# A change to a kernel

A Trainium2 kernel in Tile. Each change is traced through the code before it is run; then its result is given, and at the end why.

## The inputs

The reference program's inputs, by name, type and shape:

~~~text
x: float32 [8, 512, 256]
ctx_768: float32 [8, 64, 192]
mask_BxS2_bk0: bool [8, 64]
mask_BxS_bf1: bool [8, 512]
mask_BxS2_bf1: bool [8, 64]
L0_xattn_W_q: float32 [256, 512]
L0_xattn_W_k: float32 [192, 512]
L0_xattn_W_v: float32 [192, 512]
L0_xattn_W_o: float32 [512, 256]
L0_xattn_b_o: float32 [256]
L0_ffn_expert_sel: float32 [16, 256]
L0_ffn_keys: float32 [16, 256, 64]
L0_ffn_values: float32 [16, 64, 256]
L0_ffn_route_scale: float32 [1]
L1_xattn_Wq: float32 [256, 128]
L1_xattn_Wk: float32 [192, 128]
L1_xattn_Wv: float32 [192, 256]
L1_xattn_W_film_in: float32 [256, 512]
L1_xattn_b_film_in: float32 [512]
L1_xattn_W_film_out: float32 [256, 512]
L1_xattn_b_film_out: float32 [512]
L1_xattn_g_norm_in: float32 [256]
L1_xattn_b_norm_in: float32 [256]
L1_xattn_g_norm_out: float32 [256]
L1_xattn_b_norm_out: float32 [256]
L1_xattn_g_ffn: float32 [256]
L1_xattn_b_ffn: float32 [256]
L1_xattn_W1: float32 [256, 1024]
L1_xattn_b1: float32 [1024]
L1_xattn_W2: float32 [1024, 256]
L1_xattn_b2: float32 [256]
L1_xattn_log_dt: float32 [256]
L1_xattn_A_re: float32 [256, 64]
L1_xattn_A_im: float32 [256, 64]
L1_xattn_C_re: float32 [256, 64]
L1_xattn_C_im: float32 [256, 64]
L1_xattn_D_skip: float32 [256]
L1_xattn_mod_gate: float32 []
L1_ffn_gate_w: float32 [8, 256]
L1_ffn_ln_gamma: float32 [256]
L1_ffn_ln_beta: float32 [256]
L1_ffn_fc1s: float32 [8, 1024, 256]
L1_ffn_b1s: float32 [8, 1024]
L1_ffn_fc2s: float32 [8, 256, 1024]
L1_ffn_b2s: float32 [8, 256]
~~~

## The kernel

This version passes the check below. Parts that the changes do not touch are left out, as marked.

~~~python
import math
from types import SimpleNamespace
from contextlib import ExitStack
import concourse.bass as bass
import concourse.tile as tile
from concourse import mybir
from concourse._compat import with_exitstack
from concourse.masks import make_identity
F32 = mybir.dt.float32
I32 = mybir.dt.int32
U8 = mybir.dt.uint8
F16 = mybir.dt.float16
BF16 = mybir.dt.bfloat16
AF = mybir.ActivationFunctionType
ALU = mybir.AluOpType
AX = mybir.AxisListType
PSUM = bass.MemoryType.PSUM
DRAM = bass.MemoryType.DRAM
P = 128
B, S, D = 8, 512, 256
NT = B * S
TPB = S // P
NTILE = NT // P
SC, DC = 64, 192
H0, H1 = 8, 4
NE0, NE1 = 16, 8
FF = 1024
NF = FF // P
NSTATE = 64
KTOP0 = 4
KTOP1 = 32
CAP = NT // NE1
NQ = CAP // P
ROW = D + NE1
EPS = 1e-5
FMAX = 3.4028234663852886e38
PAD = -1e30
OUT_OF_LIST = 1024.0
TOK_SHIFT = 2048.0
IN_TIME = (0, 1, 3, 2)
SEARCH_ROUNDS = 13
ROUND = 12582912.0
INV2PI = 1.0 / (2.0 * math.pi)
PI_A = 6.28125
PI_B = 2.0 * math.pi - PI_A
SIN_MAX = 3.1415925
LN2_A = 0.693359375
LN2_B = math.log(2.0) - LN2_A
@with_exitstack
def xattn_ffn_two_layers(ctx: ExitStack, tc: tile.TileContext, a: dict, out: bass.AP):
    nc = tc.nc
    def pool(stack, name, bufs=1, **kw):
        return stack.enter_context(tc.tile_pool(name=name, bufs=bufs, **kw))
    const = pool(ctx, "const")
    pt = pool(ctx, "pt", 2, space=PSUM)
    pm = pool(ctx, "pm", 4, space=PSUM)
    po = pool(ctx, "po", 2, space=PSUM)
    small = pool(ctx, "small", 4)
    dram = pool(ctx, "dram", 1, space=DRAM)
    def ps_t():
        return pt.tile([P, 512], F32, name="ps_t")
    def ps_m():
        return pm.tile([P, 512], F32, name="ps_m")
    def ps_o():
        return po.tile([P, 512], F32, name="ps_o")
    def load(p, name, src, shape, dtype=F32, eng=None):
        t = p.tile(shape, dtype, name=name)
        (eng or nc.sync).dma_start(t, src)
        return t
    def spread_row(p, name, src, eng=None):
        return load(p, name, src.partition_broadcast(P), [P, src.shape[0]], F32, eng)
    def bcast(ap, shape):
        return ap.to_broadcast(shape)
    def tiles(b):
        return slice(b * TPB, (b + 1) * TPB)
    xr = a["x"].rearrange("(t p) d -> p t d", p=P)
    outr = out.rearrange("(t p) d -> p t d", p=P)
    mid_x = dram.tile([NT, D], F32, name="mid_x")
    midr = mid_x.rearrange("(t p) d -> p t d", p=P)
    tab = dram.tile([NT, ROW], F32, name="tab")
    tabr = tab.rearrange("(t p) d -> p t d", p=P)
    ident = const.tile([P, P], F32, name="ident")
    make_identity(nc, ident)
    ident_h = const.tile([P, P], BF16, name="ident_h")
    nc.vector.tensor_copy(ident_h, ident)
    mhalf = const.tile([P, 1], F32, name="mhalf")
    nc.gpsimd.memset(mhalf, -0.5)
    Kf = const.tile([P, 12, D], F32, name="Kf")
    scores = const.tile([P, NTILE, NE1], F32, name="scores")
    def key_bias(p, src, name):
        m8 = p.tile([P, B * SC], U8, name=name + "_u8")
        nc.scalar.dma_start(m8, src.partition_broadcast(P))
        mb = p.tile([P, B * SC], F32, name=name)
        nc.vector.tensor_scalar(mb, m8, 1.0, FMAX, ALU.subtract, ALU.mult)
        return mb
    def inv_sqrt(dst, var):
        nc.gpsimd.tensor_scalar(dst, var, EPS, None, ALU.add)
        nc.gpsimd.tensor_tensor(dst, dst, bcast(mhalf, dst.shape), ALU.pow)
    class Norm:
        def __init__(self, name, twice=False):
            self.mv = const.tile([P, NTILE, 2], F32, name="mv_" + name)
            self.rs = const.tile([P, NTILE], F32, name="rs_" + name)
            self.nm = const.tile([P, NTILE], F32, name="nm_" + name)
            self.r2 = const.tile([P, NTILE], F32, name="r2_" + name) if twice else None
        def rows(self, src, t):
            st = small.tile([P, 6], F32, name="bnst")
            nc.vector.bn_stats(st, src)
            nc.vector.bn_aggr(self.mv[:, t, :], st)
        def close(self, b):
            sl = tiles(b)
            inv_sqrt(self.rs[:, sl], self.mv[:, sl, 1])
            nc.vector.scalar_tensor_tensor(
                self.nm[:, sl], self.mv[:, sl, 0], -1.0, self.rs[:, sl], ALU.mult, ALU.mult
            )
            if self.r2 is not None:
                r2 = self.r2[:, sl]
                nc.gpsimd.tensor_tensor(r2, self.rs[:, sl], self.rs[:, sl], ALU.mult)
                nc.gpsimd.tensor_tensor(r2, r2, self.mv[:, sl, 1], ALU.mult)
                inv_sqrt(r2, r2)
        def apply(self, dst, src, t):
            nc.scalar.activation(
                dst, src, AF.Identity, bias=self.nm[:, t : t + 1], scale=self.rs[:, t : t + 1]
            )
    n_a0, n_f0, n_f1, n_out = Norm("a0"), Norm("f0"), Norm("f1"), Norm("out")
    n_a1, n_z = Norm("a1", True), Norm("z", True)
    def transposed(p, rows, name, evict=None):
# ... lines 127 to 131 left out
        dst = p.tile([P, D // P, S], F32, name=name)
# ... lines 133 to 138 left out
    def mm(ps, pairs):
        n = len(pairs)
        for i, (lhsT, rhs) in enumerate(pairs):
            nc.tensor.matmul(ps, lhsT, rhs, start=(i == 0), stop=(i == n - 1))
    def emit(parts):
        due = []
        for i, (g, n, t0, t1) in enumerate(parts):
            due += [(t0 + (t1 - t0) * (k + 0.5) / n, i) for k in range(n)]
        for _, i in sorted(due):
            next(parts[i][0], None)
        for p in parts:
            assert next(p[0], "done") == "done", p
    def two_layers(first, rhs):
        acc = [ps_o() for _ in range(TPB // 2)]
        for f in range(NF):
            h = first(f)
            yield
            for j in range(TPB):
                nc.tensor.matmul(
# ... lines 158 to 162 left out
                )
            yield
        return [v.rearrange("p (i d) -> p i d", i=2) for v in acc]
    eb = pool(ctx, "early_b")
    kblk = eb.tile([P, B, H1, SC], F32, name="kblk")
    nc.gpsimd.memset(kblk, 0.0)
    V1T = eb.tile([P, 2, B * SC], F32, name="V1T")
    sr, sl = ExitStack(), ExitStack()
    fw = pool(sr, "f0_c", side="right")
    xa = pool(sr, "xa", 3, side="right")
    f0t = pool(sr, "f0_t", 2, side="right")
    xs = {}
    def load_x(b):
        xs[b] = xa.tile([P, TPB, D], F32, name="xa")
        nc.sync.dma_start(xs[b], xr[:, tiles(b), :])
    load_x(0)
    cw = pool(sl, "a0_c")
    M0 = cw.tile([P, 2, B, H0, SC], F32, name="M0")
    VO = cw.tile([P, B, H0 // 2, D], F32, name="VO")
    with ExitStack() as s0:
# ... lines 183 to 198 left out
        kT = wp.tile([P, 4, B * SC], F32, name="kT")
        vT = wp.tile([P, 4, B * SC], F32, name="vT")
# ... lines 201 to 211 left out
        for b in range(B):
            for hp in range(2):
                ps = ps_m()
                for g in range(2):
                    for r0 in (0, 64):
                        c = 2 * hp + g
                        mm(
                            ps[r0 : r0 + 64, g * D : (g + 1) * D],
                            [(vT[r0 : r0 + 64, c, b * SC : (b + 1) * SC], wo[r0 : r0 + 64, c, :])],
                        )
                nc.vector.tensor_copy(VO[:, b, 2 * hp : 2 * hp + 2, :], ps.rearrange("p (g d) -> p g d", g=2))
        ps = ps_m()
        mm(ps, [(wk1[:, c, :], ctxT[:, c, :]) for c in range(2)])
        for h in range(H1):
            r = slice(32 * h, 32 * h + 32)
            nc.scalar.copy(kblk[r, :, h, :], ps[r].rearrange("p (b j) -> p b j", b=B))
        for m in range(2):
            ps = ps_m()
            mm(ps, [(wv1[:, c, m * P : (m + 1) * P], ctxT[:, c, :]) for c in range(2)])
            nc.scalar.copy(V1T[:, m, :], ps)
    spread = fw.tile([3 * NE0, NF, P], BF16, name="spread")
    with ExitStack() as st:
        sp_i = pool(st, "f0_i").tile([3 * NE0, FF], I32, name="sp_i")
        nc.gpsimd.iota(sp_i, [[1, NE0], [0, 64]], base=3 * NE0, channel_multiplier=-1)
        nc.vector.tensor_scalar(sp_i, sp_i, NE0 - 1, None, ALU.bitwise_and)
        nc.vector.tensor_scalar(spread.rearrange("p f n -> p (f n)"), sp_i, 0.0, None, ALU.is_equal)
    def conv_kernel(stack):
        kg = pool(stack, "kg")
        shp = [P, D]
        dskip = kg.tile([1, D], F32, name="dskip")
        Kt = kg.tile([P, TPB, D], F32, name="Kt")
        jv = kg.tile([P, 32], F32, name="jv")
        hv = kg.tile([P, 16], F32, name="hv")
        ph = kg.tile([P, 1], F32, name="ph")
        av = kg.tile(shp, F32, name="av")
        bv = kg.tile(shp, F32, name="bv")
        uc = kg.tile(shp, F32, name="uc")
        us = kg.tile(shp, F32, name="us")
        U = kg.tile([P, D // 2, 16], F32, name="U")
        kts = []
        def tt(o, i0, i1, op, eng=nc.vector):
            eng.tensor_tensor(o, i0, i1, op)
        def ts(o, i0, s1, s2, op0, op1=ALU.bypass, eng=nc.vector):
            eng.tensor_scalar(o, i0, s1, s2, op0, op1)
        def reduced(k, w):
            ts(k, w, INV2PI, ROUND, ALU.mult, ALU.add)
            ts(k, k, ROUND, None, ALU.subtract)
            nc.vector.scalar_tensor_tensor(w, k, -PI_A, w, ALU.mult, ALU.add)
            nc.vector.scalar_tensor_tensor(w, k, -PI_B, w, ALU.mult, ALU.add)
            ts(w, w, SIN_MAX, -SIN_MAX, ALU.min, ALU.max)
        def params():
            nc.sync.dma_start(dskip, a["D_skip"].rearrange("(o d) -> o d", o=1))
            nc.gpsimd.iota(jv, [[1, 32]], base=0, channel_multiplier=0, allow_small_or_imprecise_dtypes=True)
            nc.gpsimd.iota(hv, [[32, 16]], base=0, channel_multiplier=0, allow_small_or_imprecise_dtypes=True)
            nc.gpsimd.memset(ph[0:64], math.pi / 2)
            nc.gpsimd.memset(ph[64:128], 0.0)
            with ExitStack() as sp:
                params_in(pool(sp, "kp"))
            kts.append(pool(stack, "kt"))
        def params_in(kp):
            ldt = spread_row(kp, "ldt", a["log_dt"])
            are = load(kp, "are", a["A_re"], shp)
            aim = load(kp, "aim", a["A_im"], shp)
            cre = load(kp, "cre", a["C_re"], shp)
            cim = load(kp, "cim", a["C_im"], shp)
            k, r, p, dt, den, t2 = (kp.tile(shp, F32, name="kp_%d" % i) for i in range(6))
            ki = kp.tile(shp, I32, name="kp_i")
            ts(k, ldt, 1.0 / math.log(2.0), ROUND, ALU.mult, ALU.add)
            ts(k, k, ROUND, None, ALU.subtract)
            ts(k, k, -126.0, 127.0, ALU.max, ALU.min)
            nc.vector.scalar_tensor_tensor(r, k, -LN2_A, ldt, ALU.mult, ALU.add)
            nc.vector.scalar_tensor_tensor(r, k, -LN2_B, r, ALU.mult, ALU.add)
            ts(p, r, 1.0 / 8.0, 1.0, ALU.mult, ALU.add)
            for n in range(7, 0, -1):
                tt(p, p, r, ALU.mult)
                ts(p, p, 1.0 / n, 1.0, ALU.mult, ALU.add)
            ts(ki, k, 127.0, 8388608.0, ALU.add, ALU.mult)
            tt(dt, p, ki.bitcast(F32), ALU.mult)
            tt(av, dt, are, ALU.mult)
            tt(bv, dt, aim, ALU.mult)
            em1, wb, wh = k, r, p
            nc.scalar.activation(em1, av, AF.Tanh, scale=0.5)
            ts(den, em1, -1.0, 1.0, ALU.mult, ALU.add)
            nc.vector.reciprocal(den, den)
            tt(em1, em1, den, ALU.mult)
            ts(em1, em1, 2.0, None, ALU.mult)
            ts(wb, bv, 1.0, None, ALU.mult)
            ts(wh, bv, 0.5, None, ALU.mult)
            reduced(ldt, wb)
            reduced(t2, wh)
            nc.scalar.activation(wb, wb, AF.Sin)
            nc.scalar.activation(wh, wh, AF.Sin)
            q, er, ei = dt, wh, wb
            tt(q, wh, wh, ALU.mult)
            ts(q, q, 2.0, None, ALU.mult)
            ts(er, q, -1.0, 1.0, ALU.mult, ALU.add)
            tt(er, er, em1, ALU.mult)
            tt(er, er, q, ALU.subtract)
            nc.vector.scalar_tensor_tensor(ei, em1, 1.0, wb, ALU.add, ALU.mult)
            nr, ni, t1 = dt, ldt, k
            tt(nr, cre, er, ALU.mult)
            tt(t1, cim, ei, ALU.mult)
            tt(nr, nr, t1, ALU.subtract)
            tt(ni, cre, ei, ALU.mult)
            tt(t1, cim, er, ALU.mult)
            tt(ni, ni, t1, ALU.add)
            tt(t1, are, are, ALU.mult)
            tt(t2, aim, aim, ALU.mult)
            tt(t1, t1, t2, ALU.add)
            nc.vector.reciprocal(den, t1)
            dcr, dci = cre, cim
            tt(dcr, nr, are, ALU.mult)
            tt(t1, ni, aim, ALU.mult)
            tt(dcr, dcr, t1, ALU.add)
            tt(dcr, dcr, den, ALU.mult)
            tt(dci, ni, are, ALU.mult)
            tt(t1, nr, aim, ALU.mult)
            tt(dci, dci, t1, ALU.subtract)
            tt(dci, dci, den, ALU.mult)
            ts(uc[0:64], dcr[0:64], 2.0, None, ALU.mult)
            ts(us[0:64], dci[0:64], -2.0, None, ALU.mult)
            ts(uc[64:128], dci[64:128], -2.0, None, ALU.mult)
            ts(us[64:128], dcr[64:128], -2.0, None, ALU.mult)
        def u_part(c):
            n = 64
            d0 = c * n
            shape = [P, n, 16]
            dsl = slice(d0, d0 + n)
            def per_d(v):
                return bcast(v[:, dsl].unsqueeze(2), shape)
            hb = bcast(hv.unsqueeze(1), shape)
            e = kts[0].tile(shape, F32, name="k_e")
            w = kts[0].tile(shape, F32, name="k_w")
            cs = kts[0].tile(shape, F32, name="k_c")
            tt(e, per_d(av), hb, ALU.mult)
            tt(w, per_d(bv), hb, ALU.mult)
            nc.scalar.activation(e, e, AF.Exp)
            reduced(kts[0].tile(shape, F32, name="k_k"), w)
            nc.scalar.activation(cs, w, AF.Sin, scale=0.5)
            nc.scalar.activation(w, w, AF.Sin)
            tt(cs, cs, cs, ALU.mult)
            ts(cs, cs, -2.0, 1.0, ALU.mult, ALU.add)
            tt(cs, cs, per_d(uc), ALU.mult)
            tt(w, w, per_d(us), ALU.mult)
            tt(cs, cs, w, ALU.add)
            tt(U[:, d0 % (D // 2) : d0 % (D // 2) + n, :], cs, e, ALU.mult)
        def v_part(c):
            n = 32
            d0 = c * n
            shape = [P, n, 32]
            dsl = slice(d0, d0 + n)
            def per_d(v):
                return bcast(v[:, dsl].unsqueeze(2), shape)
            jb = bcast(jv.unsqueeze(1), shape)
            e = kts[0].tile(shape, F32, name="k_e")
            w = kts[0].tile(shape, F32, name="k_w")
            tt(e, per_d(av), jb, ALU.mult)
            tt(w, per_d(bv), jb, ALU.mult)
            ts(w, w, ph, None, ALU.add)
            nc.scalar.activation(e, e, AF.Exp)
            reduced(kts[0].tile(shape, F32, name="k_k"), w)
            nc.scalar.activation(w, w, AF.Sin)
            tt(e, e, w, ALU.mult)
            ps = ps_m()
            for d in range(n):
                mm(ps[0:32, d * 16 : (d + 1) * 16], [(e[:, d, :], U[:, (d0 + d) % (D // 2), :])])
            src = ps[0:32, :].rearrange("p (d a q) -> p q a d", d=32, q=4)
            for q in range(4):
                nc.vector.tensor_copy(Kt[q * 32 : (q + 1) * 32, :, d0 : d0 + n], src[:, q, :, :])
        def transform():
            FW = []
            for j, name in enumerate(("k_e", "k_w", "k_c", "k_k")):
                FW.append(kts[0].tile([P, 1024], F32, name=name))
                nc.sync.dma_start(FW[-1], a["FW"].rearrange("(j p) k -> p j k", p=P)[:, j, :])
            tt(Kt[0:1, 0, :], Kt[0:1, 0, :], dskip, ALU.add)
            for f in range(8):
                ps = ps_m()
                mm(ps[:, :D], [(FW[j][:, f * P : (f + 1) * P], Kt[:, j, :]) for j in range(TPB)])
                nc.scalar.copy(Kf[:, f, :], ps[:, :D])
            nc.vector.tensor_copy(Kf[:, 8:12, :], Kf[:, 0:4, :])
            nc.vector.tensor_copy(Kf[0:1, 8, :], Kf[0:1, 4, :])
            nc.vector.memset(Kf[0:1, 4, :], 0.0)
        steps = [params]
        for half in range(2):
            steps += [lambda c=c: u_part(c) for c in (2 * half, 2 * half + 1)]
            steps += [lambda c=c: v_part(c) for c in range(4 * half, 4 * half + 4)]
        return steps + [transform]
    a0t = pool(sl, "a0_t", 2)
    def attend0(b):
        xb = xs[b]
        for j in range(TPB):
            n_a0.rows(xb[:, j, :], b * TPB + j)
        n_a0.close(b)
        def rows(j):
            xn = a0t.tile([P, D], F32, name="xn")
            n_a0.apply(xn, xb[:, j, :], b * TPB + j)
            nc.gpsimd.tensor_tensor(xb[:, j, :], xb[:, j, :], bo, ALU.add)
            return xn
        yield
        xnT = transposed(a0t, rows, "xnT")
        yield
        def weights(j):
            ps = ps_m()
            mm(
                ps,
                [
                    (xnT[:, k, j * P : (j + 1) * P], M0[:, k, b, :, :].rearrange("p h j -> p (h j)"))
                    for k in range(2)
                ],
            )
            sc = a0t.tile([P, H0, SC], F32, name="sc", bufs=3)
            nc.vector.scalar_tensor_tensor(
                sc,
                ps.rearrange("p (h j) -> p h j", h=H0),
                0.125,
                bcast(mb0[:, b * SC : (b + 1) * SC].unsqueeze(1), [P, H0, SC]),
                ALU.mult,
                ALU.add,
            )
            mx = small.tile([P, H0], F32, name="mx0")
            nc.vector.tensor_reduce(mx, sc, AX.X, ALU.max)
            nc.vector.tensor_tensor(sc, sc, bcast(mx.unsqueeze(2), [P, H0, SC]), ALU.subtract)
            nc.scalar.activation(sc, sc, AF.Exp)
            sm = small.tile([P, H0], F32, name="sm0")
            nc.vector.tensor_reduce(sm, sc, AX.X, ALU.add)
            nc.vector.reciprocal(sm, sm)
            nc.gpsimd.tensor_tensor(sc, sc, bcast(sm.unsqueeze(2), [P, H0, SC]), ALU.mult)
            return sc
        def values(j, sc):
            pe = ps_t()
            scf = sc.rearrange("p h j -> p (h j)")
            for q in range(4):
                nc.tensor.transpose(pe[:, q * P : (q + 1) * P], scf[:, q * P : (q + 1) * P], ident)
            eT = a0t.tile([P, 4, P], F32, name="eT")
            nc.scalar.copy(eT.rearrange("p q t -> p (q t)"), pe)
            ps = ps_m()
            mm(ps[:, :D], [(eT[:, q, :], VO[:, b, q, :]) for q in range(4)])
            nc.vector.tensor_tensor(xb[:, j, :], ps[:, :D], xb[:, j, :], ALU.add)
            n_f0.rows(xb[:, j, :], b * TPB + j)
        scs = {}
        for j in range(TPB + 1):
            if j < TPB:
                scs[j] = weights(j)
                yield
            if j > 0:
                values(j - 1, scs.pop(j - 1))
                yield
        n_f0.close(b)
    routed = {}
    def route0(b):
        xb = xs[b]
        def rows(j):
            xn = f0t.tile([P, D], F32, name="xn")
            n_f0.apply(xn, xb[:, j, :], b * TPB + j)
            return xn
        xnT = transposed(f0t, rows, "xnT")
        yield
        psr = ps_m()
        for j in range(TPB):
# ... lines 471 to 474 left out
        NP = NE0 + 8 - KTOP0
        lg = f0t.tile([P, TPB, NP], F32, name="lg")
        nc.gpsimd.memset(lg[:, :, NE0:NP], PAD)
        nc.vector.tensor_copy(lg[:, :, 0:NE0], psr[:, : TPB * NE0].rearrange("p (j e) -> p j e", j=TPB))
        w = f0t.tile([P, TPB, NE0], F32, name="w")
        nc.scalar.activation(w, lg[:, :, 0:NE0], AF.Sigmoid)
        m8 = f0t.tile([P, TPB, 8], F32, name="m8")
        wrk = f0t.tile([P, TPB, NP], F32, name="wrk")
        for j in range(TPB):
            nc.vector.max(m8[:, j, :], lg[:, j, :])
        nc.vector.memset(m8[:, :, KTOP0:8], PAD)
        for j in range(TPB):
            nc.vector.match_replace(wrk[:, j, :], m8[:, j, :], lg[:, j, :], 2.0 * PAD)
        sel = f0t.tile([P, TPB, NE0], F32, name="sel")
        nc.vector.tensor_tensor(sel, wrk[:, :, 0:NE0], lg[:, :, 0:NE0], ALU.not_equal)
        nc.vector.tensor_tensor(w, w, sel, ALU.mult)
        sm = small.tile([P, TPB], F32, name="sm1")
        nc.vector.tensor_reduce(sm, w, AX.X, ALU.add)
        nc.vector.tensor_scalar(sm, sm, 1e-9, None, ALU.max)
        nc.vector.reciprocal(sm, sm)
        nc.vector.tensor_tensor(w, w, bcast(sm.unsqueeze(2), [P, TPB, NE0]), ALU.mult)
        nc.vector.tensor_scalar(w, w, rsc, None, ALU.mult)
        w3 = f0t.tile([P, TPB, 3, NE0], BF16, name="w3")
        for i in range(3):
            nc.vector.tensor_copy(w3[:, :, i, :], w)
            if i < 2:
                nc.vector.tensor_tensor(w, w, w3[:, :, i, :], ALU.subtract)
        yield
        pw = pt.tile([P, 1024], BF16, name="ps_t")
        for j in range(TPB):
            nc.tensor.transpose(
                pw[: 3 * NE0, j * P : (j + 1) * P], w3[:, j].rearrange("p i e -> p (i e)"), ident_h
            )
        wT = f0t.tile([3 * NE0, S], BF16, name="wT")
        nc.scalar.copy(wT, pw[: 3 * NE0, :S])
        routed[b] = xnT, wT
    def experts0(b):
        xb = xs[b]
        xnT, wT = routed.pop(b)
        def first(f):
            ps = ps_m()
            mm(ps, [(keys[:, k, f * P : (f + 1) * P], xnT[:, k, :]) for k in range(2)])
            wB = ps_m()
            mm(wB, [(spread[:, f, :], wT)])
            h = f0t.tile([P, S], F32, name="hT", bufs=4)
            nc.scalar.activation(h, ps, AF.Relu)
            nc.vector.tensor_tensor(h, h, wB, ALU.mult)
            return h
        for i, acc in enumerate((yield from two_layers(first, vals))):
            pair = xb[:, 2 * i : 2 * i + 2, :]
            nc.vector.tensor_tensor(pair, acc, pair, ALU.add)
            for j in (2 * i, 2 * i + 1):
                n_a1.rows(xb[:, j, :], b * TPB + j)
        n_a1.close(b)
        nc.sync.dma_start(midr[:, tiles(b), :], xb)
    steps = conv_kernel(sl)
    def build():
        for step in steps:
            step()
            yield
    def staged(b):
        load_x(b)
        yield
    ns = SimpleNamespace()
    s2l, s2r, sx = ExitStack(), ExitStack(), ExitStack()
    def convolving():
        sl.close()
        ns.xb_p = pool(sx, "xb", 4)
        ns.xi_p = pool(sx, "xi", 4)
        a1c = ns.a1c = pool(s2l, "a1_c")
        ns.wq1 = load(a1c, "wq1", a["Wq1"].rearrange("(k p) n -> p k n", p=P), [P, 2, P])
        gate = ns.gate = spread_row(a1c, "gate", a["mod_gate"])
        ns.mb1 = key_bias(a1c, a["mask2"], "mb1")
        tm8 = load(a1c, "tm8", a["tmask"], [P, NTILE], U8)
        ns.tm = a1c.tile([P, NTILE], F32, name="tm")
        nc.vector.tensor_scalar(ns.tm, tm8, 1.0 / H1, None, ALU.mult)
        with ExitStack() as st:
            tmp = pool(st, "a1_w")
            gb = [spread_row(tmp, n, a[n]) for n in ("g_in", "b_in")]
            ns.films = {
                "in": film_weights(tmp, "W_fi", "b_fi", "Fin", gb),
                "out": film_weights(tmp, "W_fo", "b_fo", "Fout"),
            }
        ns.FX = load(a1c, "FX", a["FX"].rearrange("(j p) k -> p j k", p=P), [P, 2, 1024])
        ns.a1t = pool(s2l, "a1_t", 2)
        ns.cvt = pool(s2l, "cv_t", 2)
    def dense():
        sr.close()
        late = pool(s2r, "late", side="right")
        ns.IW = load(late, "IW", a["IW"].rearrange("(f p) t -> p f t", p=P), [P, 8, 2 * P])
        ns.w1 = load(late, "w1", a["W1"].rearrange("(k p) n -> p k n", p=P), [P, 2, FF])
        ns.w2 = load(late, "w2", a["W2"].rearrange("(c p) n -> p c n", p=P), [P, NF, D])
        ns.gff = load(late, "gff", a["g_ffn"], [P, 2])
        ns.bff = load(late, "bff", a["b_ffn"], [P, 2])
        ns.b1 = load(late, "b1", a["b1"], [P, NF])
        ns.b2 = spread_row(late, "b2", a["b2"])
        ns.gout = spread_row(late, "gout", a["g_out"])
        ns.bout = spread_row(late, "bout", a["b_out"])
        ns.gwT = load(late, "gwT", a["gwT"].rearrange("(k p) n -> p k n", p=P), [P, 2, NE1])
        ns.f1t = pool(s2r, "f1_t", 2, side="right")
        ns.zt_p = pool(s2r, "z_t", side="right")
    def film_weights(tmp, wname, bname, name, gb=None):
        w = load(ns.a1c, name + "_w", a[wname].rearrange("(k p) n -> p k n", p=P), [P, 2, 2 * D])
        brow = ns.a1c.tile([65, 2 * D], F32, name=name + "_b")
        nc.sync.dma_start(brow[64:65, :], a[bname].rearrange("(o d) -> o d", o=1))
        nc.vector.tensor_scalar(brow[64:65, :], brow[64:65, :], ns.gate[64:65, :], None, ALU.mult)
        nc.vector.tensor_scalar(brow[64:65, :D], brow[64:65, :D], 1.0, None, ALU.add)
        nc.vector.tensor_scalar(w, w, ns.gate, None, ALU.mult)
        if gb is not None:
            for rows, v in ((slice(0, P), w), (slice(64, 65), brow[64:65].unsqueeze(1))):
                n = rows.stop - rows.start
                s, h = v[:, :, :D], v[:, :, D:]
                g, b_ = (bcast(t[rows].unsqueeze(1), [n, v.shape[1], D]) for t in gb)
                t = tmp.tile([P, 2, D], F32, name=name + "_t")[rows, : v.shape[1]]
                nc.vector.tensor_tensor(t, s, b_, ALU.mult)
# ... lines 590 to 592 left out
    def film(which, b):
        w, brow = ns.films[which]
        ps = ps_m()
        mm(ps[0:SC, :], [(V1T[:, k, b * SC : (b + 1) * SC], w[:, k, :]) for k in range(2)])
        F = ns.a1t.tile([65, 2 * D], F32, name="F" + which, bufs=1)
        nc.scalar.copy(F[0:SC, :], ps[0:SC, :])
        nc.gpsimd.tensor_copy(F[64:65, :], brow[64:65, :])
        return F
    xbs, xis, ams = {}, {}, {}
    def attend1(b):
        xb = xbs[b] = ns.xb_p.tile([P, TPB, D], F32, name="xb")
        nc.sync.dma_start(xb, midr[:, tiles(b), :])
        xi = xis[b] = ns.xi_p.tile([P, TPB, D], F32, name="xi")
        def rows(j):
            n_a1.apply(xi[:, j, :], xb[:, j, :], b * TPB + j)
            return xi[:, j, :]
# ... lines 609 to 611 left out
        qT = ns.a1t.tile([P, S], F32, name="qT")
        nc.scalar.copy(qT, psq)
        yield
        am = ns.a1t.tile([P, TPB, SC], F32, name="am")
        scs = []
        for j in range(TPB):
# ... lines 618 to 622 left out
            sc = ns.a1t.tile([P, H1, SC], F32, name="sc1", bufs=5)
# ... lines 624 to 631 left out
            scs.append(sc)
        yield
        for j in range(TPB):
            t = b * TPB + j
            sc = scs[j]
            wrk = ns.a1t.tile([P, H1, SC], F32, name="wrk1", bufs=3)
            top = ns.a1t.tile([P, H1, KTOP1], F32, name="top", bufs=3)
            sm = small.tile([P, H1], F32, name="sm2")
            nmx = small.tile([P, H1], F32, name="nmx")
            for i in range(0, KTOP1, 8):
# ... lines 642 to 646 left out
                if i == 0:
                    nc.vector.tensor_scalar(nmx, top[:, :, 0], -1.0, None, ALU.mult)
                yield
            nc.vector.tensor_tensor(wrk, wrk, sc, ALU.not_equal)
            for h in range(H1):
# ... lines 652 to 659 left out
            nc.vector.tensor_reduce(am[:, j, :], sc.rearrange("p h j -> p j h"), AX.X, ALU.add)
        yield
        Fin = film("in", b)
        pa = ps_t()
        for j in range(TPB):
            nc.tensor.transpose(pa[0:SC, j * P : (j + 1) * P], am[:, j, :], ident)
        amT = ams[b] = ns.a1t.tile([65, S], F32, name="amT")
# ... lines 667 to 677 left out
    def convolve(b):
        xb, xi, amT = xbs[b], xis[b], ams.pop(b)
        Fout = film("out", b)
        fold = [ns.cvt.tile([P, 2, D], F32, name="fold%d" % i, bufs=1) for i in range(2)]
        nc.vector.tensor_tensor(fold[0], xi[:, 0:2, :], xi[:, 2:4, :], ALU.add)
        nc.gpsimd.tensor_tensor(fold[1], xi[:, 0:2, :], xi[:, 2:4, :], ALU.subtract)
        yield
        yf = [None] * 8
        for f in range(4):
            ps = ps_m()
            for c in range(2):
                mm(
                    ps[:, c * D : (c + 1) * D],
                    [
                        (ns.FX[:, h, (4 * c + f) * P : (4 * c + f + 1) * P], fold[(c + f // 2) % 2][:, h, :])
                        for h in range(2)
                    ],
                )
            xf = ps.rearrange("p (c d) -> p c d", c=2)
            for o, (kk, op) in enumerate(((Kf8, ALU.subtract), (KfX, ALU.add))):
                t = ns.cvt.tile([P, 2, D], F32, name="t%d" % o)
                nc.vector.tensor_tensor(t, xf, kk[:, f], ALU.mult)
                y = ns.cvt.tile([P, D], F32, name="yf", bufs=10)
                nc.gpsimd.tensor_tensor(y, t[:, 0, :], t[:, 1, :], op)
                yf[4 * o + f] = y
            yield
        for h in range(2):
            ps = ps_m()
            for i, part in enumerate(((0, 1, 6, 7), (4, 5, 2, 3))):
                mm(ps[:, i * D : (i + 1) * D], [(ns.IW[:, f, h * P : (h + 1) * P], yf[f]) for f in part])
            yield
            even = ns.cvt.tile([P, D], F32, name="even")
            nc.scalar.copy(even, ps[:, :D])
            for j, op in ((h, ALU.add), (h + 2, ALU.subtract)):
                t = b * TPB + j
                yv = ns.cvt.tile([P, D], F32, name="yv")
                nc.vector.tensor_tensor(yv, even, ps[:, D:], op)
                u = ns.cvt.tile([P, D], F32, name="u")
                n_a1.apply(u, xb[:, j, :], t)
                psf = ps_m()
                mm(psf, [(amT[:, j * P : (j + 1) * P], Fout)])
                nc.vector.tensor_tensor(yv, yv, psf[:, :D], ALU.mult)
                nc.vector.tensor_tensor(yv, yv, psf[:, D:], ALU.add)
                nc.gpsimd.tensor_tensor(xi[:, j, :], yv, u, ALU.add)
                n_f1.rows(xi[:, j, :], t)
                yield
        n_f1.close(b)
    def dense1(b):
        xi = xis[b]
        def rows(j):
            hn = ns.f1t.tile([P, D], F32, name="hn")
            n_f1.apply(hn, xi[:, j, :], b * TPB + j)
            nc.gpsimd.tensor_tensor(xi[:, j, :], xi[:, j, :], ns.b2, ALU.add)
            return hn
        def affine(dst, src, k):
            nc.scalar.activation(dst, src, AF.Identity, bias=ns.bff[:, k : k + 1], scale=ns.gff[:, k : k + 1])
        hT = transposed(ns.f1t, rows, "hT1", affine)
        yield
        def first(f):
            ps = ps_m()
            mm(ps, [(ns.w1[:, k, f * P : (f + 1) * P], hT[:, k, :]) for k in range(2)])
            g = ns.f1t.tile([P, S], F32, name="gT", bufs=4)
            nc.scalar.activation(g, ps, AF.Gelu, bias=ns.b1[:, f : f + 1])
            return g
        for i, acc in enumerate((yield from two_layers(first, ns.w2))):
            pair = xi[:, 2 * i : 2 * i + 2, :]
            nc.vector.tensor_tensor(pair, acc, pair, ALU.add)
            for j in (2 * i, 2 * i + 1):
                n_out.rows(xi[:, j, :], b * TPB + j)
        n_out.close(b)
    def settle(b):
        xb, xi = xbs[b], xis[b]
        for j in range(TPB):
            t = b * TPB + j
            r = ns.zt_p.tile([P, D], F32, name="r_out", bufs=2)
            n_out.apply(r, xi[:, j, :], t)
            nc.gpsimd.tensor_tensor(r, r, ns.gout, ALU.mult)
            nc.gpsimd.tensor_tensor(r, r, ns.bout, ALU.add)
            nc.vector.tensor_tensor(xb[:, j, :], xb[:, j, :], r, ALU.add)
            n_z.rows(xb[:, j, :], t)
            yield
        n_z.close(b)
        z = zs[b] = ns.zt_p.tile([P, TPB, D], F32, name="z")
        for j in range(TPB):
            n_z.apply(z[:, j, :], xb[:, j, :], b * TPB + j)
            nc.gpsimd.tensor_tensor(xb[:, j, :], xb[:, j, :], z[:, j, :], ALU.add)
    zs = {}
    def offer(b):
        xis.pop(b)
        xb, z = xbs.pop(b), zs.pop(b)
        zT = transposed(ns.zt_p, lambda j: z[:, j, :], "zT")
        yield
        zt = ns.zt_p.tile([P, TPB, ROW], F32, name="zt")
        for j in range(TPB):
            t = b * TPB + j
            nc.scalar.activation(zt[:, j, :D], z[:, j, :], AF.Identity, scale=n_z.r2[:, t : t + 1])
        ps = ps_m()
        for i, j in enumerate(IN_TIME):
            mm(
                ps[:, i * NE1 : (i + 1) * NE1],
                [(zT[:, k, j * P : (j + 1) * P], ns.gwT[:, k, :]) for k in range(2)],
            )
        sl = tiles(b)
        nc.scalar.activation(scores[:, sl, :], ps[:, : TPB * NE1].rearrange("p (j e) -> p j e", j=TPB), AF.Tanh)
        nc.vector.tensor_scalar(scores[:, sl, :], scores[:, sl, :], 1.0, 0.5, ALU.add, ALU.mult)
        nc.sync.dma_start(outr[:, sl, :], xb)
        nc.gpsimd.tensor_copy(zt[:, 0:2, D:], scores[:, b * TPB : b * TPB + 2, :])
        for i, j in enumerate(IN_TIME[2:]):
            nc.gpsimd.tensor_copy(zt[:, j, D:], scores[:, b * TPB + 2 + i, :])
        nc.sync.dma_start(tabr[:, sl, :], zt)
    def once(action):
        action()
        yield
    T2 = 8.0
    parts = [(build(), len(steps) + 1, 1.2, 7.8)]
    for b in range(B):
        parts += [
            (attend0(b), 11, b, b + 1),
            (route0(b), 3, b + 1.05, b + 1.35),
            (experts0(b), 17, b + 1.5, b + 2.4),
        ]
        if b >= 3:
            parts.append((staged(b), 2, b - 0.55, b - 0.45))
    parts += [(once(convolving), 1, T2, T2), (once(dense), 1, B + 1.45, B + 1.45)]
    for b in range(B):
        t = T2 + b
        parts += [
            (attend1(b), 20, t + 0.05, t + 1),
            (convolve(b), 12, t + 1.2, t + 2.2),
            (dense1(b), 18, t + 2.25, t + 3.25),
            (settle(b), 5, t + 3.3, t + 3.45),
            (offer(b), 3, t + 3.7, t + 3.9),
        ]
    parts.append((once(s2l.close), 1, T2 + B + 1.25, T2 + B + 1.25))
    emit(parts)
    s2r.close()
    sx.close()
    last = pool(ctx, "last")
    gam = load(last, "gam", a["gamma"], [P, 2])
    bet = load(last, "bet", a["beta"], [P, 2])
    bb1 = load(last, "bb1", a["b1s"], [P, NE1 * NF])
    bb2 = last.tile([P, NE1, D], F32, name="bb2")
    nc.sync.dma_start(bb2.rearrange("p e d -> p (e d)"), a["b2s"].partition_broadcast(P))
    iota_a = last.tile([P, P], F16, name="iota_a")
    nc.gpsimd.iota(iota_a, [[1, P]], base=0, channel_multiplier=0, allow_small_or_imprecise_dtypes=True)
    tok = last.tile([P, NTILE], F32, name="tok")
    tok4 = tok.rearrange("p (b i) -> p b i", i=TPB)
    for i, j in enumerate(IN_TIME):
        nc.gpsimd.iota(
            tok4[:, :, i],
            [[S, B]],
            base=j * P - int(TOK_SHIFT),
            channel_multiplier=1,
            allow_small_or_imprecise_dtypes=True,
        )
    ones_h = last.tile([P, P], F16, name="ones_h")
    nc.gpsimd.memset(ones_h, 1.0)
    behind = last.tile([P, P], F16, name="behind")
    nc.gpsimd.memset(behind, -1.0)
    nc.gpsimd.affine_select(
        out=behind, in_=behind, compare_op=ALU.is_ge, fill=0.0, base=0, pattern=[[-1, P]], channel_multiplier=1
    )
    behind_m = last.tile([P, P], F16, name="behind_m")
    nc.gpsimd.memset(behind_m, -1.0)
    nc.gpsimd.affine_select(
        out=behind_m, in_=behind_m, compare_op=ALU.is_ge, fill=0.0, base=0, pattern=[[1, P]], channel_multiplier=-1
    )
    same_i = last.tile([P, P], I32, name="same_i")
    nc.gpsimd.iota(same_i, [[1, P]], base=P, channel_multiplier=-1)
    nc.vector.tensor_scalar(same_i, same_i, NE1 - 1, None, ALU.bitwise_and)
    same = last.tile([P, P], F16, name="same")
    nc.vector.tensor_scalar(same, same_i, 0.0, None, ALU.is_equal)
    third = last.tile([P, 3], F32, name="third")
    nc.gpsimd.iota(third, [[1, 3]], base=1, channel_multiplier=0, allow_small_or_imprecise_dtypes=True)
    step = last.tile([P, SEARCH_ROUNDS, 3], F32, name="step")
    for r in range(SEARCH_ROUNDS):
        nc.vector.tensor_scalar(step[:, r, :], third, 2.0 ** (-1 - 2 * r), None, ALU.mult)
    wpool = pool(ctx, "fc_w", 2)
    def fc_weights(e):
        f1 = wpool.tile([P, 2, FF], F32, name="fc1")
        nc.sync.dma_start(f1, a["fc1T"][e].rearrange("(k p) n -> p k n", p=P))
        f2 = wpool.tile([P, NF, D], F32, name="fc2")
        nc.sync.dma_start(f2, a["fc2T"][e].rearrange("(c p) n -> p c n", p=P))
        return f1, f2
    fcs = {e: fc_weights(e) for e in range(2)}
    scores_f = scores.rearrange("p t e -> p (t e)")
    sT = last.tile([P, 2 * P], F32, name="sT")
# ... lines 865 to 868 left out
    thr = last.tile([P, 1], F32, name="thr")
    nc.vector.memset(thr, 0.0)
    for r in range(SEARCH_ROUNDS):
        cand = small.tile([P, 3], F32, name="cand")
        nc.vector.tensor_scalar(cand, step[:, r, :], thr, None, ALU.add)
        cnt = small.tile([P, 3], F32, name="cnt")
        for i in range(3):
            ge = small.tile([P, 2 * P], F16, name="ge")
# ... lines 877 to 879 left out
        cnt_h = small.tile([P, 3], F16, name="cnt_h")
# ... lines 881 to 883 left out
        ok = small.tile([P, 3], F32, name="ok")
        taken = small.tile([P, 1], F32, name="taken")
        nc.vector.tensor_scalar(ok, pso[:, :3], CAP - 0.5, None, ALU.is_ge, ALU.add, accum_out=taken)
        nc.vector.scalar_tensor_tensor(thr, taken, 2.0 ** (-1 - 2 * r), thr, ALU.mult, ALU.add)
    thr_w = last.tile([P, P], F32, name="thr_w")
# ... lines 889 to 893 left out
    slot = last.tile(shp, F16, name="slot")
    tokq = last.tile([P, NE1, NTILE, NQ], F16, name="tokq")
    with ExitStack() as s7:
        sp = pool(s7, "sel_p")
        cat = sp.tile([P, 2, NE1, NTILE], F16, name="cat")
        tb = sp.tile([P, NE1], F32, name="tb")
# ... lines 900 to 911 left out
        seg = sp.tile([P, 2 * NE1, NTILE], F32, name="seg")
        nc.gpsimd.memset(seg, 1.0)
        nc.gpsimd.memset(seg[:, :, 0:1], 0.0)
        run = sp.tile([P, 2, NE1, NTILE], F32, name="run")
# ... lines 916 to 919 left out
        pos2 = sp.tile([P, 2, NE1, NTILE], F32, name="pos2")
# ... lines 921 to 926 left out
        pos = sp.tile(shp, I32, name="pos")
        nc.vector.scalar_tensor_tensor(pos, pos2[:, 0], OUT_OF_LIST, pos2[:, 1], ALU.add, ALU.add)
        part = sp.tile([P, 2, NE1, NTILE], I32, name="part")
# ... lines 930 to 939 left out
    def listed(e):
        hot = wk2.tile([P, NTILE, P], F16, name="hot")
# ... lines 942 to 949 left out
        idx = wk2.tile([P, NQ], I32, name="idx", bufs=3)
        nc.vector.tensor_scalar(idx, pso[:, :NQ], TOK_SHIFT, None, ALU.add)
        ys = []
        for q in range(NQ):
            y = yp.tile([P, ROW], F32, name="y")
# ... lines 955 to 963 left out
    for e in range(NE1):
# ... lines 965 to 968 left out
        def affine(dst, src, k):
            nc.scalar.activation(dst, src, AF.Identity, bias=bet[:, k : k + 1], scale=gam[:, k : k + 1])
        yT = transposed(wk2, lambda q, ys=ys: ys[q], "yT", affine)
        gT = wk2.tile([P, NF, CAP], F32, name="gT2")
        for f in range(NF):
# ... lines 974 to 977 left out
        for q in range(NQ):
            pso = ps_o()
            mm(pso[:, :D], [(gT[:, f, q * P : (q + 1) * P], f2[:, f, :]) for f in range(NF)])
            o = wk2.tile([P, D], F32, name="o", bufs=2 * NQ)
# ... lines 982 to 992 left out
def _places():
    import numpy as np
    p = np.arange(P)
    return np.concatenate([p, P + p, S - 1 - p, S - P - 1 - p])
# ... lines 997 to 1018 left out
    def c(v):
        return np.ascontiguousarray(v)
    def cols(v):
        return c(v.reshape(-1, P).T)
    def twice(v):
        return c(np.concatenate([v.T, v.T], axis=0))
# ... lines 1025 to 1076 left out
def kernel(**inputs):
    import concourse.bacc as bacc
    from concourse.bass_utils import run_bass_kernel_spmd
    arrays = _layout(inputs)
    nc = bacc.Bacc("TRN2", target_bir_lowering=False, num_devices=1)
    args = {
        n: nc.dram_tensor(f"in_{n}", v.shape, mybir.dt.from_np(v.dtype), kind="ExternalInput").ap()
        for n, v in arrays.items()
    }
    out = nc.dram_tensor("out_0", (NT, D), F32, kind="ExternalOutput").ap()
# ... lines 1087 to 1094 left out
~~~

## The check

Each version is built for the chip and then run in the instruction-level simulator with its race detector on. The run must end, and the outputs must be finite and agree with the reference within bounds. A version can fail by a data race, a semaphore race, a deadlock, NaN or inf, wrong values, a read of memory that it has not written, or a refusal by the build. The simulator fills memory that was never written with NaN and refuses most reads of bytes that still belong to an earlier tile. Tile gives a tile its slot at its first write; tiles of one tag take their slots in the order in which the code first writes them, while other ready work may be reordered; a deadlock over slots is found when the kernel is built.

## Change 1, to the kernel above

~~~diff
--- before.py
+++ after.py
@@ -39,6 +39,7 @@
 TOK_SHIFT = 2048.0
 IN_TIME = (0, 1, 3, 2)
 SEARCH_ROUNDS = 13
+BUILD_STEPS = 159
 ROUND = 12582912.0
 INV2PI = 1.0 / (2.0 * math.pi)
 PI_A = 6.28125
@@ -255,9 +256,13 @@
             eng.tensor_scalar(o, i0, s1, s2, op0, op1)
         def reduced(k, w):
             ts(k, w, INV2PI, ROUND, ALU.mult, ALU.add)
+            yield
             ts(k, k, ROUND, None, ALU.subtract)
+            yield
             nc.vector.scalar_tensor_tensor(w, k, -PI_A, w, ALU.mult, ALU.add)
+            yield
             nc.vector.scalar_tensor_tensor(w, k, -PI_B, w, ALU.mult, ALU.add)
+            yield
             ts(w, w, SIN_MAX, -SIN_MAX, ALU.min, ALU.max)
         def params():
             nc.sync.dma_start(dskip, a["D_skip"].rearrange("(o d) -> o d", o=1))
@@ -266,7 +271,7 @@
             nc.gpsimd.memset(ph[0:64], math.pi / 2)
             nc.gpsimd.memset(ph[64:128], 0.0)
             with ExitStack() as sp:
-                params_in(pool(sp, "kp"))
+                yield from params_in(pool(sp, "kp"))
             kts.append(pool(stack, "kt"))
         def params_in(kp):
             ldt = spread_row(kp, "ldt", a["log_dt"])
@@ -282,13 +287,16 @@
             nc.vector.scalar_tensor_tensor(r, k, -LN2_A, ldt, ALU.mult, ALU.add)
             nc.vector.scalar_tensor_tensor(r, k, -LN2_B, r, ALU.mult, ALU.add)
             ts(p, r, 1.0 / 8.0, 1.0, ALU.mult, ALU.add)
+            yield
             for n in range(7, 0, -1):
                 tt(p, p, r, ALU.mult)
                 ts(p, p, 1.0 / n, 1.0, ALU.mult, ALU.add)
+                yield
             ts(ki, k, 127.0, 8388608.0, ALU.add, ALU.mult)
             tt(dt, p, ki.bitcast(F32), ALU.mult)
             tt(av, dt, are, ALU.mult)
             tt(bv, dt, aim, ALU.mult)
+            yield
             em1, wb, wh = k, r, p
             nc.scalar.activation(em1, av, AF.Tanh, scale=0.5)
             ts(den, em1, -1.0, 1.0, ALU.mult, ALU.add)
@@ -296,41 +304,50 @@
             tt(em1, em1, den, ALU.mult)
             ts(em1, em1, 2.0, None, ALU.mult)
             ts(wb, bv, 1.0, None, ALU.mult)
+            yield
             ts(wh, bv, 0.5, None, ALU.mult)
-            reduced(ldt, wb)
-            reduced(t2, wh)
+            yield from reduced(ldt, wb)
+            yield
+            yield from reduced(t2, wh)
             nc.scalar.activation(wb, wb, AF.Sin)
             nc.scalar.activation(wh, wh, AF.Sin)
             q, er, ei = dt, wh, wb
             tt(q, wh, wh, ALU.mult)
+            yield
             ts(q, q, 2.0, None, ALU.mult)
             ts(er, q, -1.0, 1.0, ALU.mult, ALU.add)
             tt(er, er, em1, ALU.mult)
             tt(er, er, q, ALU.subtract)
+            yield
             nc.vector.scalar_tensor_tensor(ei, em1, 1.0, wb, ALU.add, ALU.mult)
             nr, ni, t1 = dt, ldt, k
             tt(nr, cre, er, ALU.mult)
             tt(t1, cim, ei, ALU.mult)
             tt(nr, nr, t1, ALU.subtract)
             tt(ni, cre, ei, ALU.mult)
+            yield
             tt(t1, cim, er, ALU.mult)
             tt(ni, ni, t1, ALU.add)
             tt(t1, are, are, ALU.mult)
             tt(t2, aim, aim, ALU.mult)
+            yield
             tt(t1, t1, t2, ALU.add)
             nc.vector.reciprocal(den, t1)
             dcr, dci = cre, cim
             tt(dcr, nr, are, ALU.mult)
             tt(t1, ni, aim, ALU.mult)
             tt(dcr, dcr, t1, ALU.add)
+            yield
             tt(dcr, dcr, den, ALU.mult)
             tt(dci, ni, are, ALU.mult)
             tt(t1, nr, aim, ALU.mult)
             tt(dci, dci, t1, ALU.subtract)
+            yield
             tt(dci, dci, den, ALU.mult)
             ts(uc[0:64], dcr[0:64], 2.0, None, ALU.mult)
             ts(us[0:64], dci[0:64], -2.0, None, ALU.mult)
             ts(uc[64:128], dci[64:128], -2.0, None, ALU.mult)
+            yield
             ts(us[64:128], dcr[64:128], -2.0, None, ALU.mult)
         def u_part(c):
             n = 64
@@ -344,17 +361,26 @@
             w = kts[0].tile(shape, F32, name="k_w")
             cs = kts[0].tile(shape, F32, name="k_c")
             tt(e, per_d(av), hb, ALU.mult)
+            yield
             tt(w, per_d(bv), hb, ALU.mult)
+            yield
             nc.scalar.activation(e, e, AF.Exp)
-            reduced(kts[0].tile(shape, F32, name="k_k"), w)
+            yield from reduced(kts[0].tile(shape, F32, name="k_k"), w)
+            yield
             nc.scalar.activation(cs, w, AF.Sin, scale=0.5)
             nc.scalar.activation(w, w, AF.Sin)
             tt(cs, cs, cs, ALU.mult)
+            yield
             ts(cs, cs, -2.0, 1.0, ALU.mult, ALU.add)
+            yield
             tt(cs, cs, per_d(uc), ALU.mult)
+            yield
             tt(w, w, per_d(us), ALU.mult)
+            yield
             tt(cs, cs, w, ALU.add)
+            yield
             tt(U[:, d0 % (D // 2) : d0 % (D // 2) + n, :], cs, e, ALU.mult)
+            yield
         def v_part(c):
             n = 32
             d0 = c * n
@@ -366,12 +392,17 @@
             e = kts[0].tile(shape, F32, name="k_e")
             w = kts[0].tile(shape, F32, name="k_w")
             tt(e, per_d(av), jb, ALU.mult)
+            yield
             tt(w, per_d(bv), jb, ALU.mult)
+            yield
             ts(w, w, ph, None, ALU.add)
+            yield
             nc.scalar.activation(e, e, AF.Exp)
-            reduced(kts[0].tile(shape, F32, name="k_k"), w)
+            yield from reduced(kts[0].tile(shape, F32, name="k_k"), w)
+            yield
             nc.scalar.activation(w, w, AF.Sin)
             tt(e, e, w, ALU.mult)
+            yield
             ps = ps_m()
             for d in range(n):
                 mm(ps[0:32, d * 16 : (d + 1) * 16], [(e[:, d, :], U[:, (d0 + d) % (D // 2), :])])
@@ -388,14 +419,17 @@
                 ps = ps_m()
                 mm(ps[:, :D], [(FW[j][:, f * P : (f + 1) * P], Kt[:, j, :]) for j in range(TPB)])
                 nc.scalar.copy(Kf[:, f, :], ps[:, :D])
+                yield
             nc.vector.tensor_copy(Kf[:, 8:12, :], Kf[:, 0:4, :])
             nc.vector.tensor_copy(Kf[0:1, 8, :], Kf[0:1, 4, :])
             nc.vector.memset(Kf[0:1, 4, :], 0.0)
-        steps = [params]
+        yield from params()
         for half in range(2):
-            steps += [lambda c=c: u_part(c) for c in (2 * half, 2 * half + 1)]
-            steps += [lambda c=c: v_part(c) for c in range(4 * half, 4 * half + 4)]
-        return steps + [transform]
+            for c in (2 * half, 2 * half + 1):
+                yield from u_part(c)
+            for c in range(4 * half, 4 * half + 4):
+                yield from v_part(c)
+        yield from transform()
     a0t = pool(sl, "a0_t", 2)
     def attend0(b):
         xb = xs[b]
@@ -527,11 +561,7 @@
                 n_a1.rows(xb[:, j, :], b * TPB + j)
         n_a1.close(b)
         nc.sync.dma_start(midr[:, tiles(b), :], xb)
-    steps = conv_kernel(sl)
-    def build():
-        for step in steps:
-            step()
-            yield
+    build = conv_kernel(sl)
     def staged(b):
         load_x(b)
         yield
@@ -789,7 +819,7 @@
         action()
         yield
     T2 = 8.0
-    parts = [(build(), len(steps) + 1, 1.2, 7.8)]
+    parts = [(build, BUILD_STEPS, 1.2, 7.8)]
     for b in range(B):
         parts += [
             (attend0(b), 11, b, b + 1),
@@ -806,7 +836,7 @@
             (convolve(b), 12, t + 1.2, t + 2.2),
             (dense1(b), 18, t + 2.25, t + 3.25),
             (settle(b), 5, t + 3.3, t + 3.45),
-            (offer(b), 3, t + 3.7, t + 3.9),
+            (offer(b), 2, t + 3.7, t + 3.9),
         ]
     parts.append((once(s2l.close), 1, T2 + B + 1.25, T2 + B + 1.25))
     emit(parts)
~~~

### Trace

1. The hunks, in order.
- `BUILD_STEPS = 159`: a new count for `emit`.
- `reduced`: four yields between its five Vector ops; now a generator.
- `params`, `params_in`: `yield from`; yields inside `with ExitStack() as sp`, so pool `kp` stays open across them.
- `u_part`, `v_part`: yields between ops on tags `k_e`, `k_w`, `k_c`, `k_k` of pool `kt` (bufs 1).
- `transform`: a yield after each `nc.scalar.copy(Kf[:, f, :], ps[:, :D])`.
- `conv_kernel`: now a generator, so `pool(stack, "kg")` opens at its first `next`.
- `build = conv_kernel(sl)` with 159 due points over 1.2 to 7.8.
- `offer`: count 3 becomes 2; touches `zt`, `scores`, `outr`, `tabr`, pool `z_t`.

2. Is every generator call driven? `reduced` has four callers (two in `params_in`, one each in `u_part`, `v_part`), all now `yield from`. `params_in`, `params`, `u_part`, `v_part`, `transform` likewise. No body is silently skipped.

3. Do 159 calls exhaust `build`? Yields in `params_in`: 1 after the `p` seed, 7 in the loop, 1 after `bv`, 1 after `wb`, 4 + 1 + 4 around the two `reduced`, then one each after `tt(q, wh, wh)`, the `er` subtract, `ni`, `t2`, the `dcr` add, the `dci` subtract, `uc[64:128]`: 7. Sum 26.
`u_part`: 2 + 4 + 1 + 6 = 13, four calls, 52. `v_part`: 3 + 4 + 1 + 1 = 9, eight calls, 72. `transform`: 8. Total 158. Call 159 runs the three `Kf` tail ops and ends the generator, so `assert next(p[0], "done") == "done"` holds for `build`.

4. Is the build finished before `sl.close()`? Due point k is 1.2 + 6.6·(k + 0.5)/159: k = 0 gives 1.221, k = 26 gives 2.300, k = 158 gives 7.779. `convolving` is due at 8.0. The first reader of `Kf`, `convolve(0)`, starts after 9.2. Both come after the last write in trace order.

5. Does the order of pools change? Before, `conv_kernel(sl)` was called after `a0t = pool(sl, "a0_t", 2)` too, so on `sl` the order stays `a0_c`, `a0_t`, `kg`, `kt`. `kp` lives from 1.221 to 2.300; in that window `attend0`, `route0`, `experts0` only take tiles from pools already open, and no printed line outside the build opens or closes a pool before 8.0. `kt` still opens after `kp` closes. Peak space: `kp` holds 12 tiles of 1 KiB, `kt` four tags of 4 KiB; the peak with `kt` open is unchanged.

6. Can the finer interleave deadlock over slots? `kt` tags have one slot and only `build` uses them. `u_part(c)` writes `k_e` first and last reads it in `tt(U[...], cs, e, ...)`; the next part's `k_e` write follows that read in trace order. In `transform`, `FW` takes the four tags after `v_part(7)`; `k_c` was last read in `u_part(3)`. Each new tile waits only on earlier instructions.
For `ps_m` (four slots): `v_part` has no yield between `ps = ps_m()` and the four `Kt` copies, and `transform` yields after the copy. The build holds no PSUM tile over a yield. `convolve` holds one over a yield, but runs after 9.2.

7. Are `U` halves overwritten early? Half 0: `u_part(0)`, `(1)` write columns 0:64 and 64:128 (`D // 2` = 128); `v_part(0..3)` read `U[:, 0..127]`. Half 1 rewrites both, d0 = 128 and 192 mapping to 0 and 64, after those reads; `v_part(7)` reads 96..127. Only foreign work comes between, and none of it names `U`, `av`, `bv`, `Kt`.

8. New Vector neighbours. The Trainium skill (VectorE: DVE Perf Modes) describes a hang behind an instruction whose two SBUF inputs start in different quadrants. Every two-input op in the build starts both inputs at partition 0; the `[64:128]` ops have one input. `bn_stats`/`bn_aggr`, `max`/`match_replace` and the `accum_out` ops have no yield of the build between them, since the build only advances at the other generators' own yields. Scalar now alternates Sin, Exp, Sigmoid, Tanh more often; the Trainium skill (ScalarE: Activation LUTs) says a load is placed before every activation that needs one, so this costs time only.

9. Does `offer` finish in two calls? Its body has one printed yield, after `zT = transposed(...)`; `transposed` is called as a plain function, as in `route0`. Call 1 pops `xis`, `xbs`, `zs` and transposes; call 2 runs from `zt = ...` to `nc.sync.dma_start(tabr[:, sl, :], zt)` and ends. The old count 3 disagrees with this: its third call hit an ended generator and returned the default `None`, doing nothing. The same slack shows in `staged(b), 2`, where one yield takes two calls, and `route0(b), 3` with two yields. The final assert gets "done".

10. How does the timing of `offer` move? Old points t + 3.733, 3.8 (3.867 idle); new t + 3.75, 3.85. `settle(b)` ends at t + 3.435, having written `z`, `r2` and `xb`. The next `z` (one slot) is written by `settle(b+1)` at t + 4.435, after both reads. `xb` has four slots: `attend1(b+4)` takes its tile at about t + 4.07, after the store of `xb` at t + 3.85. Last trip b = 7: t = 15, points 18.75 and 18.85; `s2l.close` at 17.25 frees `a1_c`, `a1_t`, `cv_t`, none used by `offer` (`z_t` and `late` are on `s2r`, closed after `emit`).

11. PSUM around `offer`: part 2 takes `ps_m`, writes 32 columns, and the Tanh reads them in the same call. Between 3.8 and 3.85 `convolve(b+2)` runs at its phase 1.8 to 1.85: its points are 1.2 + (k + 0.5)/12, k = 7 at 1.825. k = 5 (1.658) opened `ps` for h = 0, k = 6 (1.742) and k = 7 read `ps[:, D:]`. Before, `offer` part 2 fell inside this hold; now it falls after k = 7 and before k = 8 (1.908), which opens h = 1. `ps_m` writes inside the hold from 1.658 to 1.825: `psf` twice, and `dense1(b+1)` calls at 2.667, 2.722, 2.778 (every second call is a `first`, so one or two); the body of `transposed` in part 1 and parts of `attend1(b+3)` in its top-k loop are left out. The change moves one allocation out of the hold; part 1 stays inside the same hold (1.733 to 1.75), only crossing k = 6. No more live tiles than four follow from the printed lines.

12. Weighing. No arithmetic, operand or shape changes; both counts match their generators (158 + 1, 1 + 1), and Tile orders the reinterleaved accesses. The riskiest new thing is `kp` staying open across yields and `kg` opening late, closed by `kts.append(pool(stack, "kt"))` after the `with` and by `sl.close()` at 8.0 following the last build point at 7.779. A build refusal over pool placement or slots is possible but not shown. The version is expected to pass.

Verdict before the run: it passes the check (chance of passing: 85 in 100).

### Result

The version passed the check.

## Why change 1 passed

A near version read memory that it had not written, or went out of bounds:

~~~text
RuntimeError: Attempt to read data for sbuf tensor Kf_83 (id: 9) accessed memory that's partially uninitialized
~~~

From that version to this one:

~~~diff
--- before.py
+++ after.py
@@ -40,5 +40,5 @@
 IN_TIME = (0, 1, 3, 2)
 SEARCH_ROUNDS = 13
-BUILD_STEPS = 158
+BUILD_STEPS = 159
 ROUND = 12582912.0
 INV2PI = 1.0 / (2.0 * math.pi)
~~~

The rule comes from the code of `emit`: each part gets `n` scheduled calls, and whatever remains runs only in `assert next(p[0], "done") == "done"`, after all parts are traced. The generator has 158 yields (26 + 4·13 + 8·9 + 8), so `BUILD_STEPS = 159` gives the last call, due at 7.779, to the tail of `transform`: `nc.vector.tensor_copy(Kf[:, 8:12, :], Kf[:, 0:4, :])` and the two partition-0 fixes. That is before `convolve(0)`, first due after 9.2.

With `BUILD_STEPS = 158` call 158 stops at the yield after the copy for f = 7. The final `next` runs the tail and returns "done", so the assert holds and the build does not object, but the tail is traced after every `convolve`. Tile derives dependencies from trace order, so the reads come before the write. `Kf[:, 0:8, :]` is written and `Kf[:, 8:12, :]` is not, which matches "Kf_83 ... partially uninitialized". The reader is likely `nc.vector.tensor_tensor(t, xf, kk[:, f], ALU.mult)`; the message does not name it, and the definitions of `Kf8` and `KfX` are not printed. Before the change `len(steps) + 1` covered the whole of `transform`. Neither version was shown run on a chip.

The trace in hindsight. Steps 3 and 4 decided it: 158 yields, call 159 runs the `Kf` tail at 7.779, ahead of `convolve(0)`. Step 3 tested the count against the assert, which 158 also satisfies; the ordering in step 4 is the real guard.

Step 11 is false in "`psf` twice": the hold on `ps` opens at k = 5 (1.658) and k = 6 and k = 7 read `ps[:, D:]`, as the step says, but only the `psf` of k = 6 precedes the last read at 1.825; the `psf` of k = 7 is written after it. The rest of the timing holds: `offer` part 2 lay inside the hold at 1.8 and lies outside it at 1.85. Step 9 is false in calling `route0(b), 3` the same slack: two yields need three calls, and the third does the transposes of `w3` and sets `routed[b]`.

Steps 9 and 11 rested on the left-out `transposed`; step 4 on unprinted `Kf8`, `KfX`. The pass settles the pool and slot doubts.

To carry over. When a step list becomes a generator driven by a hand-written count, count the yields and add one for the code after the last yield. Check that this tail is traced before its readers, since the closing assert in `emit` also accepts a count that is one short.
